# A change to a kernel

A Trainium2 kernel in raw Bass. Each change is traced through the code before it is run; then its result is given, and at the end why.

## The inputs

From the reference program:

~~~python
kernel_name = 'mk_perceiver_d2_seqx_r4_8c0ce6'
~~~

The reference program's inputs, by name, type and shape:

~~~text
x: float32 [2, 256, 256]
ctx_1024: float32 [2, 4096, 256]
mask_1x1xSxS2_ik1: int32 [1, 1, 256, 4096]
L0_xattn_wq: float32 [256, 256]
L0_xattn_wk: float32 [256, 256]
L0_xattn_wv: float32 [256, 256]
L0_xattn_wo: float32 [256, 256]
L0_xattn_rel_bias: float32 [32, 16]
L0_attn_W_in: float32 [256, 1024]
L0_attn_conv_w: float32 [512, 1, 4]
L0_attn_conv_b: float32 [512]
L0_attn_W_x: float32 [512, 33]
L0_attn_A_log: float32 [512, 16]
L0_attn_D_param: float32 [512]
L0_attn_W_out: float32 [512, 256]
L0_ffn_W_r: float32 [256, 256]
L0_ffn_W_k: float32 [256, 256]
L0_ffn_W_v: float32 [256, 256]
L0_ffn_mu_r: float32 [256]
L0_ffn_mu_k: float32 [256]
L1_xattn_Wq: float32 [256, 256]
L1_xattn_bq: float32 [256]
L1_xattn_Wk: float32 [256, 256]
L1_xattn_bk: float32 [256]
L1_xattn_Wv: float32 [256, 256]
L1_xattn_bv: float32 [256]
L1_xattn_Wo: float32 [256, 256]
L1_xattn_bo: float32 [256]
L1_attn_time_decay: float32 [256]
L1_attn_time_first: float32 [256]
L1_attn_key_w: float32 [256, 256]
L1_attn_value_w: float32 [256, 256]
L1_attn_recep_w: float32 [256, 256]
L1_attn_out_w: float32 [256, 256]
L1_ffn_w_gate: float32 [1024, 256]
L1_ffn_w_up: float32 [1024, 256]
L1_ffn_w_down: float32 [256, 1024]
~~~

## The kernel

This version passes the check below. Parts that the changes do not touch are left out, as marked.

~~~python
from contextlib import ExitStack
import numpy as np
import concourse.bass as bass
from concourse import mybir
F32 = mybir.dt.float32
BF16 = mybir.dt.bfloat16
I32 = mybir.dt.int32
ALU = mybir.AluOpType
ACT = mybir.ActivationFunctionType
AX = mybir.AxisListType
B, T, D = 2, 256, 256
S = 4096
H, DH = 16, 16
R = B * T
RT = R // 128
KC = D // 128
CH = 512
NCH = B * S // CH
HG = 4
NG = H // HG
NT = S // 128
QT = NT // 4
VW = DH + 1
ROWS = 6 * DH
KROWS = ROWS + 3
DI = 512
DC = DI // 128
NS = 16
NB = 32
TW = 512
RW = 384
VEC = 640
FI = 1024
FC = FI // 128
MASKED = -1e20
# ... lines 36 to 41 stand in the diff
    return min(UNITS, -(-UNITS * i // SPREAD))
def unit(u):
    q, r = divmod(u, UNITS // 4)
    hh, r = divmod(r, 4)
    tt, c2 = divmod(r, 2)
    return q, hh, tt, 2 * q + c2
def build(nc, A, out):
    ctx = ExitStack()
    with ctx:
        def sb(name, shape, dt):
            return ctx.enter_context(nc.sbuf_tensor(name, shape, dt))
        sems = {}
        def sem(name):
            if name not in sems:
                sems[name] = ctx.enter_context(nc.semaphore(name))
            return sems[name]
        k_dram = [nc.dram_tensor(f"k_parts{L}", (H, 3 * DH, B * S), BF16, kind="Internal").ap() for L in range(2)]
        v_dram = [nc.dram_tensor(f"v_ones{L}", (NG, 128, B * NT * HG * VW), F32, kind="Internal").ap() for L in range(2)]
        q_dram = [nc.dram_tensor(f"q_parts{L}", (3, H * DH, R), BF16, kind="Internal").ap() for L in range(2)]
        bias_dram = nc.dram_tensor("bias_parts", (H, 3, 2 * VEC), BF16, kind="Internal").ap()
        x = sb("x", [128, RT, D], F32)
        xn = sb("xn", [128, RT, D], F32)
        xnT = sb("xnT", [128, KC, R], F32)
        wo_pad = sb("wo_pad", [128, NG, D], F32)
        identf = sb("identf", [128, 128], F32)
        identb = sb("identb", [128, 128], BF16)
        flipb = sb("flipb", [128, 128], BF16)
        zsel = sb("zsel", [128, HG], F32)
        onesf = sb("onesf", [128, 128], F32)
        bcself = sb("bcself", [96, 32], F32)
        bcsel = sb("bcsel", [96, 32], BF16)
        stats = sb("stats", [128, RT, 6], F32)
        mv = sb("mv", [128, RT, 2], F32)
        vare = sb("vare", [128, RT], F32)
        nhalf = sb("nhalf", [128, RT], F32)
        rstd = sb("rstd", [128, RT], F32)
        mx = sb("mx", [128, 8, 8], F32)
        mneg = sb("mneg", [128, 8], F32)
        mres = sb("mres", [128, 8], F32)
        mparts = sb("mparts", [128, 3, 8], BF16)
        zr = sb("zr", [128, 64], F32)
        cols = sb("cols", [128, 64], F32)
        fsc = sb("fsc", [128, 48], F32)
        acoef = sb("acoef", [128, DC * NS], F32)
        Kz = [sb(f"Kz{b}", [128, HG, S], BF16) for b in range(B)]
        Tz = sb("Tz", [128, H * 3 * TW], BF16)
        Vz = sb("Vz", [128, B, NT * HG * VW], F32)
        Qz = sb("Qz", [128, H * R], BF16)
        Pz = sb("Pz", [128, 8960], F32)
        OT = sb("OT", [128, NG, R], F32)
        PS = ctx.enter_context(nc.psum_tensor("PS", [128, 8, 512], F32))
        K0, K1 = (Kz[b][:, :, :].rearrange("p h s -> p (h s)").bitcast(F32) for b in range(B))
        Vf = Vz[:, :, :].rearrange("p a b -> p (a b)")
        Qf = Qz[:, :].bitcast(F32)
        OTf = OT[:, :, :].rearrange("p g r -> p (g r)")
# ... lines 97 to 104 stand in the diff
        def kres(half):
            return Pz[:, 5120 + 512 * half:5632 + 512 * half]
        def vb(s):
            return Pz[:, 6144 + 1088 * s:6144 + 1088 * s + 1088].rearrange("p (g w) -> p g w", g=NG)
        def tile3(zone, o, c, n):
            return zone[:, o:o + c * n].rearrange("p (c n) -> p c n", c=c)
        wk = [tile3(Vf, 0, KC, D), tile3(K0, 0, KC, D)]
        wv = [tile3(Vf, 512, KC, D), tile3(K0, 512, KC, D)]
        wq = [tile3(Vf, 1024, KC, D), tile3(Pz, 1536, KC, D)]
        win = tile3(K0, 1536, KC, 2 * DI)
        wx = tile3(K0, 3584, DC, 2 * NS + 1)
        wout = tile3(K0, 3716, DC, D)
        wr = tile3(Pz, 0, KC, D)
        wkey = tile3(Pz, 512, KC, D)
        wval = tile3(Pz, 1024, KC, D)
        relb = Vf[0:NB, 1600:1600 + H]
        onehot = Vf[0:NB, 1664:1664 + 2 * VEC]
        bvec = OTf[0:H, 128:128 + 2 * VEC]
        bres = Vf[0:H, 2944:2944 + 2 * VEC]
        bpart = [z.bitcast(BF16) for z in (OTf[0:H, 1408:1408 + VEC], K1[0:H, 3600:3600 + VEC], bres[:, 0:VEC])]
        bias_rows = Tz[:, 0:HG * 3 * RW].rearrange("p (h n) -> p h n", n=RW)
        bias_cols = Tz[:, HG * 3 * RW:HG * 3 * (RW + TW)].rearrange("p (h n) -> p h n", n=TW)
        qf = [tile3(K1, 0, 2, R), tile3(Pz, 2048, 2, R)]
        qr = [tile3(K1, 1024, 2, R), tile3(Pz, 3072, 2, R)]
        qpart = [[tile3(z, o + 512 * a, 2, R // 2).bitcast(BF16) for a in range(3)] for z, o in ((K1, 2048), (Qf, 0))]
        bo_row = Pz[:, 8640:8896]
        maskall = Tz[:, 0:4 * S]
        masks = Tz[:, 0:2 * S].rearrange("p (t s) -> p t s", t=2)
        maskTs = Tz[:, 2 * S:4 * S].rearrange("p (i t) -> p i t", i=NT)
        gateq = Tz[:, 4 * S:4 * S + KC * FI].rearrange("p (k n) -> p k n", k=KC)
        upq = Tz[:, 4 * S + KC * FI:4 * S + 2 * KC * FI].rearrange("p (k n) -> p k n", k=KC)
        downq = Tz[:, 4 * S + 2 * KC * FI:4 * S + 2 * KC * FI + FC * D].rearrange("p (k n) -> p k n", k=FC)
        maski = [K0[:, 6400:7424].bitcast(I32), K1[:, 7168:8192].bitcast(I32)]
        XW = T + 3
        xin = K1[:, 0:DC * B * XW].rearrange("p (m b t) -> p m b t", m=DC, b=B)
        xc = tile3(K1, 2072, DC, R)
        uu = tile3(K1, 4120, DC, R)
        dt = K1[:, 6168:6680]
        abar = [PS[:, 2 + m_ % 2, :] for m_ in range(DC)]
        dbx = [tile3(Vf, 2048, DC, R), tile3(K1, 2072, DC, R)]
        res = tile3(Qf, 0, DC, R)
        Bc = [Qf[:, 2048:2560], Qf[:, 2560:3072]]
        tmp = Qf[:, 3072:3584]
        tmp2 = Qf[:, 3584:4096]
        hc = tile3(OTf, 0, DC, R)
        bcp = Tz[0:96, 24064:24576]
        bt32 = Pz[0:32, 8320:8576].bitcast(BF16)
        yg = tile3(K1, 0, DC, R)
        xcd = hc
        ysum = [PS[:, m_, :] for m_ in range(2)] + \
            [Tz[:, 4 * S + 1024 * m_:4 * S + 1024 * m_ + 1024].bitcast(F32) for m_ in range(2)]
        xr = tile3(Vf, 0, KC, R)
        xk = tile3(Vf, 1024, KC, R)
        rg = tile3(Vf, 2048, RT, D)
        ka = tile3(Qf, 0, KC, R)
        kq = tile3(Qf, 1024, KC, R)
        gated = tile3(Qf, 2048, RT, D)
        CB, CD, CW = 0, 4, 8
        CMR, CMK, CNR, CNK = 24, 26, 28, 30
        CBQ, CBK, CBV = 32, 34, 36
        CTD, CTF, CDP = 40, 42, 44
        def col(c):
            return cols[:, c:c + 1]
        block = ctx.enter_context(nc.Block())
        chain = [0]
        def mark(i_):
            chain[0] += 1
            i_.then_inc(sem("dve_chain"), 1)
        def settle(e):
            e.wait_ge(sem("dve_chain"), chain[0])
# ... lines 175 to 185 stand in the diff
                e.wait_ge(sem(f"kv_lo{half}"), c + NCH * L + 2)
                for part in range(3):
                    dst = k_dram[L].rearrange("h (a d) s -> h a d s", a=3)[8 * half:8 * half + 8, part, :, bass.ds(c * CH, CH)]
                    e.dma_start(dst, kb(s, half, part)).then_inc(sem(f"kv_kstored{s}"), 16)
            e.wait_ge(sem("kv_vcopied"), 4 * (c + NCH * L) + 6)
            w = 4 * HG * VW
            e.dma_start(v_dram[L].rearrange("g p w -> p g w")[:, :, bass.ds(c * w, w)], vb(s))\
# ... lines 193 to 203 stand in the diff
                    between(2 * half)
                e.wait_ge(sem("kv_vcopied"), 4 * c + 2 * half + 2)
# ... lines 206 to 212 stand in the diff
                    between(2 * half + 1)
        def kv_value_tile(s, half, st):
            t = 2 * half + st
            to = vb(s).rearrange("p g (t h w) -> p g t h w", t=4, w=VW)[:, :, t, :, 0:DH]
            return to, PS[:, 6, st * D:st * D + D].rearrange("p (g h d) -> p g h d", g=NG, d=DH)
        def kv_act_hi(e, L, i, s, half):
            c = 2 * i + s + NCH * L
            if half == 0:
                e.wait_ge(sem(f"kv_kstored{s}"), 96 * (i + NCH // 2 * L + 1))
            e.wait_ge(sem(f"kv_kps{half}"), c + 1)
            e.activation(kb(s, half, 0), PS[:, 4 + half, :], ACT.Identity,
                         bias=col(CBK + half) if L else 0.0).then_inc(sem(f"kv_hi{half}"), 1)
        def kv_act_values(e, L, i, s, half):
            c = 2 * i + s + NCH * L
            if half == 0:
                e.wait_ge(sem(f"kv_vstored{s}"), 16 * (i + NCH // 2 * L + 1))
            e.wait_ge(sem("kv_vps"), 2 * c + 1 + half)
            for st in range(2):
                to, of = kv_value_tile(s, half, st)
                e.activation(to, of, ACT.Identity).then_inc(sem("kv_vcopied"), 1)
        def kv_act_mid(e, L, i, s, half):
            c = 2 * i + s + NCH * L
            e.wait_ge(sem(f"kv_res{half}"), c + 2)
            e.activation(kb(s, half, 1), kres(half), ACT.Identity).then_inc(sem(f"kv_mid{half}"), 1)
        def kv_act(e, i, s):
            kv_act_hi(e, 0, i, s, 0)
            kv_act_values(e, 0, i, s, 0)
            kv_act_hi(e, 0, i, s, 1)
            for half in range(2):
                kv_act_mid(e, 0, i, s, half)
        def kv_dve(e, L, i, s, between=None):
            c = 2 * i + s + NCH * L
            for half in range(2):
                if between and half == 0:
                    between(0)
                e.wait_ge(sem(f"kv_hi{half}"), c + 1)
                e.wait_ge(sem(f"kv_lo{half}"), c + 1)
                if L == 0:
                    e.tensor_tensor(kres(half), PS[:, 4 + half, :], kb(s, half, 0), ALU.subtract)\
                        .then_inc(sem(f"kv_res{half}"), 1)
                else:
                    e.scalar_tensor_tensor(out=kres(half), in0=PS[:, 4 + half, :], scalar=col(CBK + half),
                                           in1=kb(s, half, 0), op0=ALU.add, op1=ALU.subtract)\
                        .then_inc(sem(f"kv_res{half}"), 1)
                if between:
                    between(1 + half)
                if half == 1 and L == 0:
                    e.wait_ge(sem(f"kv_vstored{s}"), 16 * (i + NCH // 2 * L + 1))
                    e.wait_ge(sem("kv_vps"), 2 * c + 2)
                    for st in range(2):
                        to, of = kv_value_tile(s, half, st)
                        e.tensor_copy(to, of).then_inc(sem("kv_vcopied"), 1)
            if between:
                between(3)
        def kv_pool(e, L, i, s):
            c = 2 * i + s + NCH * L
            for half in range(2):
                e.wait_ge(sem(f"kv_mid{half}"), c + 1)
                e.tensor_tensor(kb(s, half, 2), kres(half), kb(s, half, 1), ALU.subtract)\
                    .then_inc(sem(f"kv_lo{half}"), 1)
        def kv_begin(e, L):
            for s in range(2):
                v = vb(s).rearrange("p g (t w) -> p g t w", w=VW)
                for g in range(NG):
                    e.memset(v[:, g, :, DH:VW], 1.0).then_inc(sem("kv_ones"), 1)
            e.wait_ge(sem("kv_ones"), 2 * NG * (L + 1))
        def kv_credits(e):
            for half in range(2):
                e.sem_inc(sem(f"kv_res{half}"), 1)
                e.sem_inc(sem(f"kv_lo{half}"), 1)
            e.sem_inc(sem("kv_vcopied"), 2)
            for s in range(2):
                e.sem_inc(sem(f"kv_kstored{s}"), 96)
                e.sem_inc(sem(f"kv_vstored{s}"), 16)
        def ln_dve(e, k, transposed=True):
            for r in range(RT):
                mark(e.bn_stats(stats[:, r, :], x[:, r, :]))
            settle(e)
            for r in range(RT):
                mark(e.bn_aggr(mv[:, r, :], stats[:, r, :]))
# ... lines 293 to 304 left out
        def ln_pe(e, k):
            for c in range(KC):
                for r in range(RT):
                    e.wait_ge(sem("ln_norm"), RT * k + r + 1)
                    m = e.transpose(PS[:, c, r * 128:r * 128 + 128], xn[:, r, c * 128:c * 128 + 128], identf[:, :])
                m.then_inc(sem("ln_tps"), 1)
# ... lines 311 to 313 left out
        def q_pe(e, L, k):
            e.wait_ge(sem("ln_T"), 2 * (k + 1))
            e.wait_ge(sem(f"ld_wq{L}"), 16)
            for half in range(2):
                for c in range(KC):
                    m = e.matmul(PS[:, 2 + half, :], wq[L][:, c, half * 128:half * 128 + 128], xnT[:, c, :],
                                 start=(c == 0), stop=(c == KC - 1))
                m.then_inc(sem("q_ps"), 1)
# ... lines 322 to 341 left out
        def q_load(e, L):
            e.wait_ge(sem("q_stored"), 3 * 16 * (L + 1))
            for rows, part in enumerate([0, 0, 0, 1, 1, 2]):
                e.dma_start(Qz[DH * rows:DH * rows + DH, :].rearrange("p (h r) -> p h r", h=H),
                            q_dram[L][part].rearrange("(h d) r -> d h r", d=DH)).then_inc(sem("q_loaded"), 16)
# ... lines 347 to 349 left out
        def at_step(L, g, b, scale, more=0):
            return at_group(g, 2 * scale, (2 * NG * L + b) * scale + more)
        def at_load_keys(e, L, g, b, q):
            w = S // 4
            for rows in (3 * DH, 2 * DH, DH):
                r0 = {3: 0, 2: 3, 1: 5}[rows // DH] * DH
                src = k_dram[L][bass.ds(at_group(g, HG), HG), 0:rows, b * S + q * w:b * S + q * w + w]
                e.dma_start(Kz[b][r0:r0 + rows, :, q * w:q * w + w], src.rearrange("h r s -> r h s"))\
                    .then_inc(sem(f"at_k{b}{q}"), 16)
        def at_load_values(e, L, g, b, q):
            w = QT * HG * VW
            o = b * NT * HG * VW + q * w
            src = v_dram[L][bass.ds(at_group(g, 1), 1), :, o:o + w].rearrange("g p w -> (g p) w")
            e.dma_start(Vz[:, b, q * w:q * w + w], src).then_inc(sem(f"at_v{b}{q}"), 16)
        def at_load(e, L, g, b):
            for q in range(4):
                e.wait_ge(sem("at_pv"), at_step(L, g, b, NT, QT * (q + 1) + 4 - 2 * NT))
                at_load_keys(e, L, g, b, q)
                at_load_values(e, L, g, b, q)
        def at_pe_unit(e, L, g, b, u, banks=UBANK):
# ... lines 370 to 375 left out
            m = e.matmul(PS[:, bank, :], Qz[0:ROWS, bass.ds(at_group(g, 4 * R, hh * R + b * T + tt * 128), 128)],
# ... lines 377 to 394 left out
        def at_pe_scores(e, L, g, b, i):
# ... lines 396 to 400 left out
            for hh in range(HG):
# ... lines 402 to 409 left out
                q = Qz[0:KROWS, bass.ds(at_group(g, 4 * R, hh * R + b * T), T)]
# ... lines 411 to 444 left out
        def at_dve_unit(e, L, g, b, u, banks=UBANK):
# ... lines 446 to 471 left out
        def at_act_rows(e, L, g, b):
            e.wait_ge(sem("at_rows"), at_step(L, g, b, 1, 1))
            for k in range(2):
                p0 = 96 - 32 * k
                to = Qz[96:99, bass.ds(at_group(g, 4 * R, 2 * k * R), 2 * R)].rearrange("p (h r) -> p h r", h=2)
                e.activation(to[:, :, b * T:b * T + T], PS[p0:p0 + 3, 4, :].rearrange("p (h t) -> p h t", h=2),
                             ACT.Identity).then_inc(sem("at_qrows"), 1)
        def at_act_out(e, L, g, b):
# ... lines 480 to 482 left out
            e.activation(OTf[:, bass.ds(at_group(g, R, b * T), T)], PS[:, 6, 0:T], ACT.Identity)\
# ... lines 484 to 506 left out
        def bias_table(g, more, width):
            of = bias_dram[bass.ds(at_group(g, HG), HG)]
            return bass.AP(of.tensor, of.offset + more, [[1, 128], [2 * VEC, 3 * HG], [1, width]])
        def bias_load_rows(e, g, first=False):
            if not first:
                e.wait_ge(sem("at_seen"), at_step(0, (g[0], g[1] - 1), 1, UNITS, UNITS // 4 + 3))
            e.dma_start(bias_rows, bias_table(g, VEC + 1, RW)).then_inc(sem("bias_rows"), 16)
        def bias_load_cols(e, g, first=False):
            if not first:
                e.wait_ge(sem("at_scores"), at_step(0, (g[0], g[1] - 1), 1, NT, 3))
            e.dma_start(bias_cols, bias_table(g, 0, TW)).then_inc(sem("bias_cols"), 16)
        def at_load_all(e, L):
            with e.Fori(1, NG) as g:
                if L == 0:
                    bias_load_rows(e, (g, 0))
                at_load(e, L, (g, 0), 0)
                if L == 0:
                    bias_load_cols(e, (g, 0))
                at_load(e, L, (g, 0), 1)
        def at_pe(e, L):
# ... lines 527 to 533 left out
            with e.Fori(0, NG - 1) as g:
# ... lines 535 to 539 left out
        def at_dve(e, L):
# ... lines 541 to 543 left out
            with e.Fori(1 - L, NG) as g:
# ... lines 545 to 547 left out
        def early_units(do, e, i, s, cuts):
            def between(place):
                for k in range(*cuts[place:place + 2]):
# ... lines 551 to 555 left out
        def at_act(e, L):
# ... lines 557 to 564 left out
            with e.Fori(1, NG) as g:
# ... lines 566 to 571 left out
        def fin_pe(e, L):
# ... lines 573 to 587 left out
            for r in range(RT):
                for g in range(NG):
                    m = e.matmul(PS[:, 5 + 2 * (r // 2), (r % 2) * D:(r % 2) * D + D], OT[:, g, r * 128:r * 128 + 128],
# ... lines 591 to 611 left out
        def proj_pe(e, lhs, w, n):
            for r in range(RT):
                for m_ in range(n):
                    m = e.matmul(PS[:, 2 + r // 2, (r % 2) * D:(r % 2) * D + D], lhs(m_, r), w[:, m_, :],
# ... lines 616 to 623 left out
        def ssm_slots(e, slot):
            with e.Fori(0, NS // 2 - 1) as i:
# ... lines 626 to 629 left out
        def ssm_pe(e):
# ... lines 631 to 656 left out
            def spread_b(n):
                e.wait_ge(sem("ssm_hc"), 4 * n + 4)
                e.wait_ge(sem("ssm_bcopied"), n + 1)
                e.matmul(PS[:, 7, :], bcsel[0:96, bass.ds(n, 1)].broadcast_to([96, 128]), bcp,
                         start=True, stop=True).then_inc(sem("ssm_b"), 1)
            def spread_c(n, more):
# ... lines 663 to 665 left out
                e.matmul(PS[:, 7, :], bcsel[0:96, bass.ds(n + NS, 1)].broadcast_to([96, 128]), bcp,
# ... lines 667 to 672 left out
            def slot(i, s, more=True):
# ... lines 674 to 676 left out
                kv_pe(e, 1, i, s, lambda place: spread_c(n, more) if place == 1 else None)
# ... lines 678 to 682 left out
        def ssm_act(e):
# ... lines 684 to 707 left out
            def decays(n, ms):
                for m_ in ms:
                    e.wait_ge(sem("ssm_scan"), 4 * n + m_ + 1)
                    e.activation(v3(abar[m_])[:, :, 1:T], v3(dt)[:, :, 1:T], ACT.Exp,
                                 scale=acoef[:, bass.ds(n * DC + m_, 1)]).then_inc(sem("ssm_abar"), 1)
# ... lines 713 to 751 left out
        def ssm_dve(e):
# ... lines 753 to 798 left out
            def slot(i, s, more=True):
                work = {0: scans, 1: outputs}
                kv_dve(e, 1, i, s, lambda place: work[place](2 * i + s, s) if place in work else None)
# ... lines 802 to 810 left out
        def mask_load(e, i, s):
            e.dma_start(maski[s], A["mask_pieces"][bass.ds(2 * i + s, 1)].rearrange("o p n -> (o p) n"))\
# ... lines 813 to 816 left out
        def mask_dve(e, i, s):
            e.wait_ge(sem(f"mask_ld{s}"), 16 * (i + 1))
            e.tensor_scalar(maskall[:, bass.ds((2 * i + s) * 1024, 1024)], maski[s], 0.0, MASKED,
# ... lines 820 to 842 left out
        def mix_pe(e):
# ... lines 844 to 850 left out
            e.wait_ge(sem("kv_res1"), 2 * NCH + 1)
            e.wait_ge(sem("ssm_hc"), 4 * NS + 8)
            for r in range(RT):
                for c in range(KC):
                    m = e.matmul(PS[:, (5, 7)[r // 2], (r % 2) * D:(r % 2) * D + D], xr[:, c, r * 128:r * 128 + 128],
# ... lines 856 to 867 left out
        wval1 = tile3(K0, 0, KC, D)
        wrec1 = tile3(K0, 512, KC, D)
        wout1 = tile3(K0, 1024, KC, D)
# ... lines 871 to 956 left out
        wst = [OTf[:, :], Pz[:, 4096:6144], Pz[:, 6144:8192]]
        WQ = [("w_down", downq), ("w_gate", gateq), ("w_up", upq)]
        wsum, wmean, wscale = fsc[:, 0:3], fsc[:, 3:6], fsc[:, 6:9]
        def wq_load(e, j):
            e.dma_start(wst[j], A[WQ[j][0]]).then_inc(sem(f"wq_ld{j}"), 16)
# ... lines 962 to 976 left out
        def wq_pe(e, j):
            e.wait_ge(sem("wq_sum"), j + 1)
            e.wait_ge(sem("kv_vcopied"), 8 * NCH + 2)
# ... lines 980 to 982 left out
        def wq_dve(e, j):
            e.wait_ge(sem("wq_ps"), 3)
            e.tensor_scalar(wmean[:, j:j + 1], PS[:, 6, 256 + j:257 + j], 1.0 / (D * FI), EPS, ALU.mult, ALU.max)\
# ... lines 986 to 989 left out
        xa = tile3(K0, 0, RT, D)
# ... lines 991 to 996 left out
        y = tile3(Qf, 0, RT, D)
# ... lines 998 to 1039 left out
            product(2)
            rounded(1)
            product(3)
            ff_dve_out(e, 0)
            rounded(2)
            ff_dve_out(e, 1)
            rounded(3)
            ff_dve_out(e, 2)
            ff_dve_out(e, 3)
        def ff_dve_out(e, r):
            s = r % 2
            e.wait_ge(sem("ff_down"), r + 1)
            e.scalar_tensor_tensor(out=y[:, r, :], in0=PS[:, 4 * s + 1, 0:D], scalar=dsc[:, r:r + 1], in1=x[:, r, :],
                                   op0=ALU.mult, op1=ALU.add).then_inc(sem("ff_y"), 1)
        def ff_pe(e):
            e.wait_ge(sem("ff_quant"), 1)
            for k in range(KC):
                for r in range(RT):
                    o = (k * RT + r) * 128
                    m = e.transpose(PS[:, 0, :].bitcast(BF16)[:, o:o + 128], xq[:, r, k * 128:k * 128 + 128], identb[:, :])
            m.then_inc(sem("ff_xtps"), 1)
            e.wait_ge(sem("ff_xqT"), 1)
            def up(r):
                s = r % 2
                if r >= 2:
                    e.wait_ge(sem("ff_h"), r - 1)
                for w, o, name in ((gateq, 0, "ff_gate"), (upq, 2, "ff_up")):
                    for h in range(2):
                        for k in range(KC):
                            m = e.matmul(PS[:, 4 * s + o + h, :], xqT[:, k, r * 128:r * 128 + 128],
                                         w[:, k, h * 512:h * 512 + 512], start=(k == 0), stop=(k == KC - 1))
                    m.then_inc(sem(name), 1)
            def down(r):
                s = r % 2
                e.wait_ge(sem("ff_quant"), r + 2)
                if r < 2:
                    e.wait_ge(sem("ff_h"), r + 3)
                else:
                    e.wait_ge(sem("ff_y"), r - 1)
                for c in range(FC):
                    m = e.transpose(PS[:, 4 * s, :].bitcast(BF16)[:, c * 128:c * 128 + 128], hq[s][:, c * 128:c * 128 + 128],
                                    identb[:, :])
                m.then_inc(sem("ff_htps"), 1)
                e.wait_ge(sem("ff_hqT"), r + 1)
                for c in range(FC):
                    m = e.matmul(PS[:, 4 * s + 1, 0:D], hqT[s][:, c, :], downq[:, c, :], start=(c == 0), stop=(c == FC - 1))
                m.then_inc(sem("ff_down"), 1)
            for r in range(RT):
                up(r)
            for r in range(RT):
                down(r)
        def ff_act(e):
            minus_round = col(51)
            e.wait_ge(sem("ff_clip"), 1)
            e.activation(xq[:, :, :], xa[:, :, :], ACT.Identity, bias=minus_round).then_inc(sem("ff_quant"), 1)
            def hidden(r):
                e.wait_ge(sem("ff_clip"), r + 2)
                if r >= 2:
                    e.wait_ge(sem("ff_htps"), r - 1)
                e.activation(hq[r % 2], ha, ACT.Identity, bias=minus_round).then_inc(sem("ff_quant"), 1)
            e.wait_ge(sem("ff_scales"), 1)
            def silu(r):
                s = r % 2
                e.wait_ge(sem("ff_gate"), r + 1)
                e.activation(hf[r], PS[:, 4 * s:4 * s + 2, :].rearrange("p a n -> p (a n)"), ACT.Silu,
                             scale=gsc[:, r:r + 1]).then_inc(sem("ff_silu"), 1)
            silu(0)
            silu(1)
            silu(2)
            hidden(0)
            silu(3)
            for r in range(RT):
                s = r % 2
                e.wait_ge(sem("ff_htps"), r + 1)
                if r >= 2:
                    e.wait_ge(sem("ff_down"), r - 1)
                e.activation(hqT[s].rearrange("p k t -> p (k t)"), PS[:, 4 * s, :].bitcast(BF16), ACT.Identity)\
                    .then_inc(sem("ff_hqT"), 1)
                if r + 1 < RT:
                    hidden(r + 1)
# ... lines 1120 to 1142 stand in the diff
                if i == 1:
# ... lines 1144 to 1149 stand in the diff
            for q in range(2):
                at_load_values(sp, 0, (0, 0), 0, q)
                at_load_keys(sp, 0, (0, 0), 1, 2 + q)
            for b, q in ((0, 2), (0, 3), (1, 0), (1, 1), (1, 2), (1, 3)):
                at_load_values(sp, 0, (0, 0), b, q)
            at_load_all(sp, 0)
            sp.wait_ge(sem("at_pv"), NT * (2 * NG - 1) + 4)
# ... lines 1157 to 1164 stand in the diff
            mask_load(sp, 0, 0)
# ... lines 1166 to 1172 stand in the diff
                kv_store(sp, 1, 7, s)
            for s in range(2):
                sp.wait_ge(sem(f"kv_kstored{s}"), 96 * 17)
                sp.wait_ge(sem(f"kv_vstored{s}"), 16 * 17)
            for name, to in (("wkey", wkey), ("wr", wr), ("wval", wval), ("bo", bo_row)):
                sp.dma_start(to, A[name]).then_inc(sem("ld_mix"), 16)
            sp.dma_start(wq[1], A["wq1"]).then_inc(sem("ld_wq1"), 16)
            sp.wait_ge(sem("rows_proj"), PROJ["ssm"] + RT)
            sp.wait_ge(sem("mask_done"), 16)
            for q in range(4):
                at_load_keys(sp, 1, (0, 0), 0, q)
            for j in range(3):
                wq_load(sp, j)
            q_store(sp, 1)
            q_load(sp, 1)
            for q in range(4):
                at_load_values(sp, 1, (0, 0), 0, q)
                at_load_keys(sp, 1, (0, 0), 1, q)
            for q in range(4):
                at_load_values(sp, 1, (0, 0), 1, q)
            at_load_all(sp, 1)
            sp.wait_ge(sem("at_pv"), NT * (4 * NG - 1) + 4)
            for name, to in (("tm_val", wval1), ("tm_rec", wrec1), ("tm_out", wout1)):
                sp.dma_start(to, A[name]).then_inc(sem("ld_tm"), 16)
            for r in range(RT):
                sp.wait_ge(sem("ff_y"), r + 1)
                sp.dma_start(out[r], y[:, r, :]).then_inc(sem("stored"), 16)
            sp.wait_ge(sem("stored"), 16 * RT)
        @block.gpsimd
        def _(pool):
            kv_credits(pool)
            kv_begin(pool, 0)
            at_begin(pool)
            pool.memset(nhalf[:, :], -0.5).then_inc(sem("c_pool"), 1)
            pool.memset(onesf[:, :], 1.0).then_inc(sem("c_pool"), 1)
            pool.memset(wo_pad[:, :, :], 0.0).then_inc(sem("c_pool"), 1)
            pool.wait_ge(sem("c_pool"), 3)
            ln_pool(pool, 0)
            with pool.Fori(0, NCH // 2) as i:
                for s in range(2):
                    kv_pool(pool, 0, i, s)
            pool.wait_ge(sem("at_ocopied"), 2 * NG + 2)
            kv_begin(pool, 1)
            ln_pool(pool, 1)
            ssm_pool(pool)
            ln_pool(pool, 2)
            ln_pool(pool, 3)
            wq_pool(pool)
            ln_pool(pool, 4)
            ln_pool(pool, 5)
        @block.scalar
        def _(act):
            act.dma_start(identf[:, :], A["ident"]).then_inc(sem("ld_ident"), 16)
            act.dma_start(wq[0], A["wq0"]).then_inc(sem("ld_wq0"), 16)
            act.dma_start(wk[0], A["wk0"]).then_inc(sem("ld_wkv0"), 16)
            act.dma_start(wv[0], A["wv0"]).then_inc(sem("ld_wkv0"), 16)
            act.dma_start(relb, A["rel_bias"]).then_inc(sem("ld_small"), 16)
            act.dma_start(onehot, A["onehot"]).then_inc(sem("ld_small"), 16)
            act.dma_start(OTf[:, 0:128], A["flip"]).then_inc(sem("ld_small"), 16)
            act.dma_start(cols[:, 0:46], A["cols"]).then_inc(sem("ld_small"), 16)
            act.dma_start(zsel[:, :], A["zsel"]).then_inc(sem("ld_small"), 16)
            act.dma_start(bcself[:, :], A["bcsel"]).then_inc(sem("ld_small"), 16)
            act.dma_start(acoef[:, :], A["alog"]).then_inc(sem("ld_small"), 16)
            act.wait_ge(sem("c_pool"), 3)
            for j in range(HG):
                act.dma_start(wo_pad[32 * j:32 * j + DH, :, :], A["wo0"][j]).then_inc(sem("ld_wo0"), 16)
            ln_act(act, 0)
            with act.Fori(0, 4) as i:
                for s in range(2):
                    kv_act(act, i, s)
            act.wait_ge(sem("q_stored"), 3 * 16)
            for i in range(4, 8):
                for s in range(2):
                    kv_act(act, i, s)
                    at_act_ones(act, s, i - 4)
            act.wait_ge(sem("ld_small"), 16 * 7)
            act.activation(acoef[:, :], acoef[:, :], ACT.Exp).then_inc(sem("c_exp"), 1)
            at_act(act, 0)
            ln_act(act, 1)
            ssm_act(act)
            ln_act(act, 2)
            mix_act(act)
            ln_act(act, 3)
            wq_act(act)
            at_act(act, 1)
            ln_act(act, 4)
            tm_act(act)
            ff_act(act)
        @block.vector
        def _(dve):
            mark(dve.memset(col(51), -ROUND))
            dve.wait_ge(sem("ld_ident"), 16)
            dve.tensor_copy(identb[:, :], identf[:, :]).then_inc(sem("c_identb"), 1)
            dve.wait_ge(sem("ld_x"), 16)
            ln_dve(dve, 0)
            kv_dve(dve, 0, 0, 0)
            q_dve(dve, 0)
            kv_dve(dve, 0, 0, 1)
            dve.wait_ge(sem("bias_ps"), 1)
            link(dve, dve.tensor_copy(bvec, PS[0:H, 0:3, :].rearrange("p a n -> p (a n)")[:, 0:2 * VEC]))
            link(dve, dve.tensor_scalar(bres, bvec, bvec[:, 0:1], None, ALU.subtract))
            for part in range(3):
                dve.tensor_copy(bpart[part], bvec if part == 2 else bres).then_inc(sem("bias_parts"), 1)
                if part < 2:
                    dve.wait_ge(sem("bias_parts"), part + 1)
                    link(dve, dve.tensor_tensor(bvec if part else bres, bres, bpart[part], ALU.subtract))
                if part == 0:
                    kv_dve(dve, 0, 1, 0)
            kv_dve(dve, 0, 1, 1)
            dve.wait_ge(sem("ld_small"), 16 * 7)
            dve.tensor_copy(bcsel[:, :], bcself[:, :]).then_inc(sem("c_dve"), 1)
            dve.tensor_copy(flipb[:, :], OTf[:, 0:128]).then_inc(sem("c_flipb"), 1)
            mark(dve.tensor_scalar(cols[:, CNR:CNR + 4], cols[:, CMR:CMR + 4], -1.0, 1.0, ALU.mult, ALU.add))
            link(dve, dve.tensor_scalar(cols[:, CDP:CDP + 2], cols[:, CTD:CTD + 2], 0.0, None, ALU.max))
            with dve.Fori(2, 4) as i:
                for s in range(2):
                    kv_dve(dve, 0, i, s)
            for i in range(4, 8):
                for s in range(2):
                    kv_dve(dve, 0, i, s, early_units(at_dve_unit, dve, i, s, (0, 2, 5, 6, 8)))
            dve.wait_ge(sem("c_exp"), 1)
            dve.tensor_scalar(acoef[:, :], acoef[:, :], -1.0, None, ALU.mult).then_inc(sem("c_dve"), 1)
            dve.wait_ge(sem("kv_vcopied"), 4 * NCH + 2)
            dve.memset(PS[:, 6, 0:T], 0.0).then_inc(sem("at_zero"), 1)
            at_dve(dve, 0)
            fin_dve(dve, 0)
            ln_dve(dve, 1)
            ssm_dve(dve)
            ln_dve(dve, 2)
            mix_dve(dve)
            ln_dve(dve, 3)
            q_dve(dve, 1)
            dve.wait_ge(sem("ln_norm"), 4 * RT)
            dve.wait_ge(sem("ld_mix"), 16 * 4)
            for r in range(RT):
                mark(dve.tensor_tensor(x[:, r, :], x[:, r, :], bo_row, ALU.add))
            for j in range(3):
                wq_dve(dve, j)
            dve.wait_ge(sem("kv_vcopied"), 8 * NCH + 2)
            dve.memset(PS[:, 6, 0:T], 0.0).then_inc(sem("at_zero"), 1)
            at_dve(dve, 1)
            tm_dve_decay(dve)
            fin_dve(dve, 1)
            ln_dve(dve, 4)
            tm_dve(dve)
            ln_dve(dve, 5, transposed=False)
            ff_dve(dve)
# ... lines 1320 to 1329 stand in the diff
            for bank, c in enumerate(range(0, 2 * VEC, 512)):
# ... lines 1331 to 1337 stand in the diff
            pe.wait_ge(sem("c_flipb"), 1)
            pe.wait_ge(sem("bias_parts"), 3)
            for i in range(4, 8):
                for s in range(2):
                    kv_pe(pe, 0, i, s, early_units(at_pe_unit, pe, i, s, (0, 2, 4, 6, 8)))
            pe.wait_ge(sem("at_zero"), 1)
            pe.wait_ge(sem("kv_res0"), NCH + 1)
            pe.wait_ge(sem("kv_res1"), NCH + 1)
            at_pe(pe, 0)
            fin_pe(pe, 0)
            ln_pe(pe, 1)
            ssm_pe(pe)
            ln_pe(pe, 2)
            mix_pe(pe)
            ln_pe(pe, 3)
            q_pe(pe, 1, 3)
            for j in range(3):
                wq_pe(pe, j)
            pe.wait_ge(sem("at_zero"), 2)
            pe.wait_ge(sem("mask_done"), 16)
            at_pe(pe, 1)
            fin_pe(pe, 1)
            ln_pe(pe, 4)
            tm_pe(pe)
            ff_pe(pe)
def bias_buckets():
    n = np.arange(VEC)
    rel = (3 * 128 - 1) - n
    nb = NB // 2
    exact = nb // 2
    rp = np.abs(rel)
    far = np.log(np.maximum(rp, 1).astype(np.float32) / np.float32(exact)) / np.float32(np.log(128 / exact))
    large = np.minimum(exact + (far * np.float32(nb - exact)).astype(np.int32), nb - 1)
    return (rel > 0) * nb + np.where(rp < exact, rp, large)
def kernel(**inputs):
    import numpy as _np
    import concourse.bacc as _bacc
    from concourse import mybir as _mybir
    from concourse.bass_utils import run_bass_kernel_spmd as _run
    a = {k: _np.asarray(v) for k, v in inputs.items()}
    def halves(w, n):
        return w.reshape(n, 128, -1).transpose(1, 0, 2)
    def column(v, n):
        return v.reshape(n, 128).T
    def padded_bv(v):
        o = _np.zeros((4, 32, NG), _np.float32)
        o[:, 0:DH, :] = v.reshape(NG, HG, DH).transpose(1, 2, 0)
        return o.reshape(128, NG)
    def heads(w):
        return w.reshape(NG, HG, DH, D).transpose(1, 2, 0, 3)
    cols = _np.zeros((128, 46), _np.float32)
    for at, v in ((0, column(a["L0_attn_conv_b"], DC)), (4, column(a["L0_attn_D_param"], DC)),
                  (8, halves(a["L0_attn_conv_w"].reshape(DI, 4), DC).reshape(128, 16)),
                  (24, column(a["L0_ffn_mu_r"], KC)), (26, column(a["L0_ffn_mu_k"], KC)),
                  (32, column(a["L1_xattn_bq"], KC)), (34, column(a["L1_xattn_bk"], KC)),
                  (36, padded_bv(a["L1_xattn_bv"])),
                  (40, column(a["L1_attn_time_decay"], KC)), (42, column(a["L1_attn_time_first"], KC))):
        cols[:, at:at + v.shape[1]] = v
    mask = a["mask_1x1xSxS2_ik1"].reshape(T, S)
    mask_ts = mask.reshape(2, 128, S).transpose(1, 0, 2).reshape(128, 8, 1024)
    mask_st = mask.T.reshape(NT, 128, T).transpose(1, 0, 2).reshape(128, 8, 1024)
    buckets = bias_buckets()
    onehot = (_np.concatenate([buckets, buckets[::-1]])[None, :] == _np.arange(NB)[:, None]).astype(_np.float32)
    zsel = _np.zeros((128, HG), _np.float32)
    zsel[_np.arange(HG) * 32 + DH, _np.arange(HG)] = 1.0
    arrays = {
        "x": a["x"].reshape(RT, 128, D).transpose(1, 0, 2),
        "ctxT": a["ctx_1024"].reshape(NCH, CH, KC, 128).transpose(0, 3, 2, 1),
        "mask_pieces": _np.concatenate([mask_ts, mask_st], 1).transpose(1, 0, 2),
        "cols": cols,
        "ident": _np.eye(128, dtype=_np.float32),
        "flip": _np.eye(128, dtype=_np.float32)[:, ::-1],
        "zsel": zsel,
        "bcsel": _np.tile(_np.eye(32, dtype=_np.float32), (3, 1)),
        "onehot": onehot,
        "rel_bias": a["L0_xattn_rel_bias"],
        "alog": halves(a["L0_attn_A_log"], DC).transpose(0, 2, 1).reshape(128, NS * DC),
        "wq0": halves(a["L0_xattn_wq"], KC), "wk0": halves(a["L0_xattn_wk"], KC), "wv0": halves(a["L0_xattn_wv"], KC),
        "wo0": heads(a["L0_xattn_wo"]),
        "win": halves(a["L0_attn_W_in"], KC), "wx": halves(a["L0_attn_W_x"], DC), "wout": halves(a["L0_attn_W_out"], DC),
# ... lines 1418 to 1420 left out
        "bo": _np.broadcast_to(a["L1_xattn_bo"], (128, D)),
# ... lines 1422 to 1432 left out
    out = nc.dram_tensor("out_rows", (RT, 128, D), _mybir.dt.float32, kind="ExternalOutput").ap()
# ... lines 1434 to 1436 left out
    return r.results[0]["out_rows"].reshape(B, T, D)
~~~

## The check

Each version is built for the chip and then run in the instruction-level simulator with its race detector on. The run must end, and the outputs must be finite and agree with the reference within bounds. A version can fail by a data race, a semaphore race, a deadlock, NaN or inf, wrong values, a read of memory that it has not written, or a refusal by the build. The simulator fills memory that was never written with NaN and refuses most reads of bytes that still belong to an earlier tile.

## Change 1, to the kernel above

~~~diff
--- before.py
+++ after.py
@@ -36,6 +36,7 @@
 LOWEST = -3.0e38
 ROUND = 12582912.0
 EPS = 1e-5
+CTX = 4
 UNITS = 2 * HG * (S // CH)
 SPREAD = 28
 def units_before(i):
@@ -97,8 +98,9 @@
         junk = Pz[:, 8192:8960].bitcast(BF16).rearrange("p (a n) -> p a n", a=3)
         def probs(i):
             return Pz[:, 1024 * (i % 4):1024 * (i % 4) + 1024]
-        def ctxb(s):
-            return Pz[:, 1024 * s:1024 * s + 1024].rearrange("p (k s) -> p k s", k=KC)
+        def ctxb(L, k):
+            of = Pz[:, 1024 * k:1024 * k + 1024] if L else Tz[:, 12288 + 2048 * k:14336 + 2048 * k].bitcast(F32)
+            return of.rearrange("p (k s) -> p k s", k=KC)
         def kb(s, half, part):
             o = 2048 + 1536 * s + 256 * (3 * half + part)
             return Pz[:, o:o + 256].bitcast(BF16)
@@ -175,11 +177,17 @@
         def link(e, i_):
             mark(i_)
             settle(e)
-        def kv_load(e, L, i, s):
-            e.dma_start(ctxb(s), A["ctxT"][bass.ds(2 * i + s, 1)].rearrange("o p k s -> (o p) k s")).then_inc(sem(f"kv_ctx{s}"), 16)
-        def kv_load_ahead(e, L, i, s):
-            e.wait_ge(sem("kv_vps"), 2 * (2 * i + s + NCH * L + 1))
-            kv_load(e, L, i + 1, s)
+        def kv_load0(e, c):
+            e.dma_start(ctxb(0, c % CTX), A["ctxT"][c]).then_inc(sem(f"kv_ctx{c % CTX}"), 16)
+        def kv_load0_ahead(e, c):
+            if c + CTX < NCH:
+                e.wait_ge(sem("kv_vps"), 2 * (c + 1))
+                kv_load0(e, c + CTX)
+        def kv_load1(e, i, s):
+            e.dma_start(ctxb(1, s), A["ctxT"][bass.ds(2 * i + s, 1)].rearrange("o p k s -> (o p) k s")).then_inc(sem(f"kv_ctx{s}"), 16)
+        def kv_load1_ahead(e, i, s):
+            e.wait_ge(sem("kv_vps"), 2 * (2 * i + s + NCH + 1))
+            kv_load1(e, i + 1, s)
         def kv_store(e, L, i, s):
             c = 2 * i + s
             for half in range(2):
@@ -193,11 +201,16 @@
                 .then_inc(sem(f"kv_vstored{s}"), 16)
         def kv_pe(e, L, i, s, between=None):
             c = 2 * i + s + NCH * L
-            e.wait_ge(sem(f"kv_ctx{s}"), 16 * (i + NCH // 2 * L + 1))
+            if L:
+                ctx = ctxb(1, s)
+                e.wait_ge(sem(f"kv_ctx{s}"), 16 * (i + NCH // CTX + 1))
+            else:
+                ctx = ctxb(0, c % CTX)
+                e.wait_ge(sem(f"kv_ctx{c % CTX}"), 16 * (c // CTX + 1))
             for half in range(2):
                 e.wait_ge(sem(f"kv_res{half}"), c + 1)
                 for k in range(KC):
-                    m = e.matmul(PS[:, 4 + half, :], wk[L][:, k, half * 128:half * 128 + 128], ctxb(s)[:, k, :],
+                    m = e.matmul(PS[:, 4 + half, :], wk[L][:, k, half * 128:half * 128 + 128], ctx[:, k, :],
                                  start=(k == 0), stop=(k == KC - 1))
                 m.then_inc(sem(f"kv_kps{half}"), 1)
                 if between:
@@ -206,7 +219,7 @@
                 for st in range(2):
                     t = 2 * half + st
                     for k in range(KC):
-                        m = e.matmul(PS[:, 6, st * D:st * D + D], ctxb(s)[:, k, t * 128:t * 128 + 128], wv[L][:, k, :],
+                        m = e.matmul(PS[:, 6, st * D:st * D + D], ctx[:, k, t * 128:t * 128 + 128], wv[L][:, k, :],
                                      start=(k == 0), stop=(k == KC - 1))
                 m.then_inc(sem("kv_vps"), 1)
                 if between:
@@ -1120,23 +1133,11 @@
         @block.sync
         def _(sp):
             sp.dma_start(x[:, :, :], A["x"]).then_inc(sem("ld_x"), 16)
-            kv_load(sp, 0, 0, 0)
-            kv_load(sp, 0, 0, 1)
+            for c in range(CTX):
+                kv_load0(sp, c)
             for i in range(NCH // 2):
-                if i == 2:
-                    q_load(sp, 0)
-                if i == 3:
-                    sp.wait_ge(sem("bias_stored"), 48)
-                    bias_load_rows(sp, (0, 0), first=True)
-                if i >= 2:
-                    for s in range(2):
-                        sp.wait_ge(sem(f"kv_kstored{s}"), 96 * i)
-                    at_load_keys(sp, 0, (0, 0), (i - 2) // 4, (i - 2) % 4)
-                if i == 4:
-                    bias_load_cols(sp, (0, 0), first=True)
                 for s in range(2):
-                    if i < NCH // 2 - 1:
-                        kv_load_ahead(sp, 0, i, s)
+                    kv_load0_ahead(sp, 2 * i + s)
                     kv_store(sp, 0, i, s)
                 if i == 0:
                     q_store(sp, 0)
@@ -1144,6 +1145,16 @@
                     for part in range(3):
                         sp.wait_ge(sem("bias_parts"), part + 1)
                         sp.dma_start(bias_dram[:, part, :], bpart[part]).then_inc(sem("bias_stored"), 16)
+                    q_load(sp, 0)
+                if i == 2:
+                    sp.wait_ge(sem("bias_stored"), 48)
+                    bias_load_rows(sp, (0, 0), first=True)
+                if 1 <= i < NCH // 2 - 1:
+                    for s in range(2):
+                        sp.wait_ge(sem(f"kv_kstored{s}"), 96 * (i + 1))
+                    at_load_keys(sp, 0, (0, 0), (i - 1) // 4, (i - 1) % 4)
+                if i == 4:
+                    bias_load_cols(sp, (0, 0), first=True)
             for s in range(2):
                 sp.wait_ge(sem(f"kv_kstored{s}"), 96 * 9)
                 sp.wait_ge(sem(f"kv_vstored{s}"), 16 * 9)
@@ -1157,8 +1168,8 @@
             for name, to in (("wk1", wk[1]), ("wv1", wv[1]), ("win", win), ("wx", wx), ("wout", wout)):
                 sp.dma_start(to, A[name]).then_inc(sem("ld_mid"), 16)
             sp.wait_ge(sem("at_ocopied"), 2 * NG + 2)
-            kv_load(sp, 1, 0, 0)
-            kv_load(sp, 1, 0, 1)
+            kv_load1(sp, 0, 0)
+            kv_load1(sp, 0, 1)
             sp.wait_ge(sem("fin_proj"), RT)
             for j in range(HG):
                 sp.dma_start(wo_pad[32 * j:32 * j + DH, :, :], A["wo1"][j]).then_inc(sem("ld_wo1"), 16)
@@ -1166,7 +1177,7 @@
             mask_load(sp, 0, 1)
             with sp.Fori(0, 7) as i:
                 for s in range(2):
-                    kv_load_ahead(sp, 1, i, s)
+                    kv_load1_ahead(sp, i, s)
                     kv_store(sp, 1, i, s)
                     mask_load_ahead(sp, i, s)
             for s in range(2):
@@ -1320,10 +1331,8 @@
         @block.tensor
         def _(pe):
             pe.wait_ge(sem("c_identb"), 1)
-            ln_pe(pe, 0)
-            q_pe(pe, 0, 0)
             pe.wait_ge(sem("ld_wkv0"), 32)
-            kv_pe(pe, 0, 0, 0)
+            kv_pe(pe, 0, 0, 0, lambda place: (ln_pe(pe, 0), q_pe(pe, 0, 0)) if place == 1 else None)
             kv_pe(pe, 0, 0, 1)
             pe.wait_ge(sem("q_part"), 1)
             pe.wait_ge(sem("ld_small"), 16 * 7)
@@ -1331,7 +1340,7 @@
                 w = min(512, 2 * VEC - c)
                 m = pe.matmul(PS[0:H, bank, 0:w], relb, onehot[:, c:c + w], start=True, stop=True)
             m.then_inc(sem("bias_ps"), 1)
-            with pe.Fori(1, 4) as i:
+            for i in range(1, 4):
                 for s in range(2):
                     kv_pe(pe, 0, i, s)
             pe.wait_ge(sem("q_loaded"), 6 * 16)
~~~

### Trace

1. Hunks in order.
- `CTX = 4` is new.
- `ctxb(L, k)`: for L=1 it is Pz[1024k:1024k+1024] as before; for L=0 it is Tz[12288+2048k:14336+2048k] viewed as F32.
- `kv_load`/`kv_load_ahead` split into `kv_load0*` (static c, semaphores kv_ctx0..3) and `kv_load1*` (kv_ctx0..1).
- `kv_pe` picks a local `ctx` and a new wait count, and both matmul groups read it.
- The sync block preloads four chunks. `q_load`, `bias_load_rows`, the key loads and `bias_load_cols` move to the end of an iteration, with indices and counts shifted.
- The layer 1 calls are renamed.
- On PE, `ln_pe` and `q_pe` move inside the first `kv_pe`, and `Fori(1, 4)` becomes a Python range.

2. Does the new buffer fit and have legal form? Tz has 16*3*512 = 24576 bf16 columns. Slots are 12288..14336, 14336..16384, 16384..18432 and 18432..20480. Each holds 2048 bf16 = 1024 F32 = KC*CH = 2*512. The byte offset 24576 is a multiple of 4. `A["ctxT"][c]` is 128 x 2 x 512 and matches the destination. PE reads SBUF, so both operands are legal. No SBUF is added.

3. Who else touches these Tz bytes during layer 0? `bias_rows` is 0..4608. `bias_cols` runs from 4608 to 12*(384+512) = 10752. `bcp` starts at 24064. `maskall` (0..16384), the `ysum` pieces (16384..18432) and the quantised weights from 16384 do overlap, but their writers come after `at_dve(dve, 0)` and `fin_dve(dve, 0)`, which consume PE work issued after all sixteen chunks. The body of `at_begin` is left out; nothing printed shows it writing Tz.

4. Slot reuse. c=0: SP waits `kv_vps` >= 2, which both value groups of chunk 0 give; the key groups precede them, and matmuls complete in program order. Then chunk 4 goes to slot 0. c=5: wait 12, chunk 9 into slot 1. c=11: wait 24, chunk 15 into slot 3. c=12: no load and no wait. The WAR is closed by `e.wait_ge(sem("kv_vps"), 2 * (c + 1))`.

5. Semaphore counts. Chunk c waits kv_ctx{c%4} for 16*(c//4+1): chunk 0 gives 16, chunk 7 gives 32 on kv_ctx3, chunk 15 gives 64 on kv_ctx3. Could two in-flight DMAs share a semaphore and fill each other's count, the hazard described in the Trainium skill's DMA page? Load c+4 is issued only after chunk c's matmuls, hence after PE passed the earlier count. No two overlap. Layer 1 starts with kv_ctx0 = kv_ctx1 = 64; its first wait is 16*(0+4+1) = 80, and i=7 waits 192 = 64 + 8*16. Balanced.

6. Names and loop variables. `ctx` in `kv_pe` shadows the ExitStack, but only locally; `sem` closes over the outer one. `c % CTX` needs a Python int: the PE calls for layer 0 are i=0, the new `range(1, 4)` and range(4, 8), all static. ACT, DVE and Pool keep Fori but never form the ctx index. In layer 1 a loop register reaches only `i + NCH // CTX + 1`, which is affine.

7. Does PE deadlock with LN inside chunk 0? Half 0 waits `kv_res0` >= 1 (a credit) and `kv_vcopied` >= 2 (a credit of 2). The key group, then the value group, raise kv_kps0 and kv_vps to 1. Place 1 (2*half+1 with half=0) then runs `ln_pe`, needing ln_norm from DVE/Pool, which run LN first. `q_pe` needs ln_T; ACT runs `ln_act(act, 0)` before any `kv_act`, and its visible input is ln_tps, given by `ln_pe`. The middle lines of ln_dve/ln_act are left out, but nothing visible there needs half 1.
Half 1 waits kv_res1 >= 1 (a credit), then kv_vcopied >= 4, which ACT gives after `kv_act_values` half 0. ACT's hi for half 1 waits kv_kps1, issued before that wait. DVE's `kv_dve(0,0,0)` ends on kv_vps >= 2 and then enters `q_dve`; q_ps has already been raised. At place 3 the lambda returns None. The cycle does not close.

8. Banks in that window: the kv groups use 4, 5, 6; `ln_pe` 0, 1; `q_pe` 2, 3. PE's bias matmuls into 0..2 still follow `q_part` >= 1. Transposes need identf, covered by `c_identb`, and wk/wv are covered by `ld_wkv0` >= 32, whose DMAs ACT issues before any wait.

9. SP order. Old top of iteration i equals new end of iteration i-1. Keys: old i=2..7 gave index 0..5 with wait 96*i; new i=1..6 gives index 0..5 with wait 96*(i+1). These are the same places and the same counts. `q_load` was at the top of 2 and is now at the end of 1. `bias_load_rows` was at the top of 3 and is now at the end of 2, after the bias_stored wait. Only `bias_load_cols` is really later, from the top of 4 to the end of 4.

10. Is the key wait sound with iteration i's stores on the same semaphore? At i=1 the wait is 192 while six more stores per slot may be in flight. Yet `kv_store(i)` waits kv_lo, which follows mid, res and hi, and `kv_act_hi` for i waited kv_kstored >= 96*(i+1) before those stores could issue. So iteration i-1 had fully landed. Index 0 needs chunks 0 and 1, index 5 needs chunks 10 and 11 (i=5): correct. For (b=1, q=0) at i=5, K1 held the q pieces and `bpart[1]`; q_stored 48 and bias_stored 48 were waited for earlier on SP.

11. Could the later `bias_load_cols` deadlock? It follows stores of chunks 8 and 9, which need PE chunks 8 and 9 with early units. Those units draw from `bias_rows`, loaded at i=2; their lines are partly left out. Column bias belongs to the transposed scores, reached in `at_pe` after all chunks as far as printed lines show. The `bias_cols` destination 4608..10752 is clear of the context slots.

12. SP progress at i=1: vps >= 6 for c=2 needs PE chunk 2, after the bias matmul and q_part. `q_store` waits at i=0 only for q parts, and DVE reaches `q_dve` before chunk 1. Chunk 3's DVE part follows the bias loop, which needs no SP action. Progress holds. At c >= 12 dropping the kv_vps wait leaves the stores guarded by kv_lo and kv_vcopied.

13. Layer 1 loads into Pz 0..2048 remain behind `at_ocopied` >= 2*NG+2, after the probabilities there. Layer 0 now leaves Pz 0..2048 free earlier, which removes a conflict.

14. Weighing: no fault is found. The riskiest access is the layer 0 context in Tz 12288..20480, closed by the bias extents ending at 10752 and by the kv_vps wait for reuse. Residual doubt sits in the omitted `at_begin` and early-unit lines. The forecast is a pass.

Verdict before the run: it passes the check (chance of passing: 88 in 100).

### Result

The version passed the check. It also gave the right result on a Trainium2 chip.

## Why change 1 passed

A near version deadlocked:

~~~text
DeadlockException: Deadlock detected!
simulate(): machine quiescent with 40 timeline(s) still parked — deadlock:
  core 0 I-1348: parked on SemWait { wait: SyncWait { sync_type: semaphore, id: 162, ant_name: Some("kv_mid0"), wait_mode: sem_ge_reg, wait_value: None, wait_reg: Some("Pool_tmp_1345") }, receive_overhead_ns: 35 }
  core 0 I-1641: parked on SemWait { wait: SyncWait { sync_type: semaphore, id: 181, ant_name: Some("ln_tps"), wait_mode: sem_ge_imm, wait_value: Some(1), wait_reg: None }, receive_overhead_ns: 8 }
[cut]
~~~

From that version to this one:

~~~diff
--- before.py
+++ after.py
@@ -1333,7 +1333,5 @@
             pe.wait_ge(sem("c_identb"), 1)
             pe.wait_ge(sem("ld_wkv0"), 32)
-            kv_pe(pe, 0, 0, 0)
-            ln_pe(pe, 0)
-            q_pe(pe, 0, 0)
+            kv_pe(pe, 0, 0, 0, lambda place: (ln_pe(pe, 0), q_pe(pe, 0, 0)) if place == 1 else None)
             kv_pe(pe, 0, 0, 1)
             pe.wait_ge(sem("q_part"), 1)
~~~

The order in which PE serves layer norm and the first context chunk could most easily have closed a cycle. In `kv_pe`, half 1 of chunk 0 must pass `e.wait_ge(sem("kv_vcopied"), 4 * c + 2 * half + 2)`, a value of 4. `kv_credits` gives 2. The other 2 come from ACT's `kv_act_values` for half 0, and ACT issues that only after `ln_act(act, 0)`.

The near version issued `ln_pe(pe, 0)` after the whole of `kv_pe(pe, 0, 0, 0)`. PE then stood at 4, while the transposes that raise `ln_tps` lay behind that wait. The message prints I-1641 parked on `ln_tps` >= 1. That is likely ACT inside `ln_act`, whose body is left out. I-1348, with a Pool register, waits on `kv_mid0`, which ACT raises later. The cut message does not print PE's own wait.

Here the lambda runs `ln_pe` and `q_pe` at `place == 1`. That is after half 0's value group and before half 1, where `kv_pe` has needed only credits and the load of chunk 0 (`kv_ctx0`). `ln_tps` is raised, ACT goes on, and `kv_vcopied` reaches 4. The deciding rule comes from the code: an engine's stream passes its waits in program order, so an increment must not stand behind a wait that depends on it.

The trace in hindsight. Step 7 decided it: it walked the credits, the wait for 4 and ACT's order, which is the near version's cycle.

Two steps hold false words. Step 6 says a loop register "reaches only `i + NCH // CTX + 1`"; through `c` it also reaches the `kv_res` and `kv_vcopied` waits. Step 12 says the bias loop "needs no SP action". It contains `kv_dve(dve, 0, 1, 0)`, whose `kv_hi0` rests on `kv_kstored0` >= 192: 96 of credit and 96 from SP's stores of chunk 0. SP can issue those, so progress holds.

Steps 3, 7 and 11 leaned on left-out lines: `at_begin`, the layer norm bodies and the early units. The pass settles these doubts for this program, and the chip result was right too.

To carry over. When work is moved within an engine's stream and the streams start on semaphore credits, count how far each wait gets on credits alone, and check that the moved increment is issued before the first wait that depends on it.
